# A change to a kernel

A Trainium2 kernel in raw Bass. Each change is traced through the code before it is run; then its result is given, and at the end why.

## The inputs

From the reference program:

~~~python
kernel_name = 'mk_prb_d1_jaxref_r4_4f3c0f'
~~~

The reference program's inputs, by name, type and shape:

~~~text
L0_attn_x: float32 [8, 1024, 256]
L0_attn_Wq: float32 [256, 256]
L0_attn_Wk: float32 [256, 256]
L0_attn_Wv: float32 [256, 256]
L0_attn_Eq: float32 [129, 16]
L0_attn_Ek: float32 [129, 16]
L0_attn_Ev: float32 [129, 16]
L0_ffn_w_router: float32 [256, 8]
L0_ffn_wi: float32 [8, 256, 1024]
L0_ffn_wo: float32 [8, 1024, 256]
~~~

## The kernel

This version passes the check below. Parts that the changes do not touch are left out, as marked.

~~~python
from contextlib import ExitStack
import concourse.bass as bass
import concourse.mybir as mybir
import numpy as np
F32, BF16 = mybir.dt.float32, mybir.dt.bfloat16
ALU, ACT, AX = mybir.AluOpType, mybir.ActivationFunctionType, mybir.AxisListType
P = 128
B, S, D = 8, 1024, 256
H, HD = 16, 16
NT = S // P
DH = D // P
E, CAP, F = 8, 128, 1024
FT = F // P
MAXD = 64
NH = B * H
GH = 4
NG = NH // GH
SLOTS = 6
# ... lines 19 to 24 stand in the diff
EPS = 1e-5
Q_SLOTS = (0, 0, 0, 1, 1, 2)
K_SLOTS = (2, 0, 1, 0, 1, 0)
Q128, Q0, K128, K0 = range(4)
def ge(eng, s, value):
    if not (isinstance(value, int) and value <= 0):
        eng.wait_ge(s, value)
def turns(eng, n, body):
    body(0)
    with eng.Fori(1, n) as k:
        body(k)
def dram(nc, name, shape, dt, kind="Internal"):
    return nc.dram_tensor(name, shape, dt, kind=kind).ap()
class Scratch:
    def __init__(self, nc):
        self.opnd = dram(nc, "opnd", (4, SLOTS, B, D, S), BF16)
        self.vals = dram(nc, "vals", (NH, P, NT, 2, VW), F32)
        self.pos = dram(nc, "pos", (B, P, NT * E), F32)
# ... lines 43 to 49 stand in the diff
        self.skew = dram(nc, "skew", (4, P, NT, 2 * P), F32)
        self.prow = dram(nc, "prow", (8, P, WIN), F32)
def tables_phase(nc, sem, i, scr):
    with ExitStack() as ctx:
        sb = lambda n, s, d=F32: ctx.enter_context(nc.sbuf_tensor(n, s, d))
        NX, NU = P + 1, 3 * P
        ekx, eqx = sb("t_ekx", [KR, NX]), sb("t_eqx", [KR, NX])
        equ = sb("t_equ", [KR, NU])
        cols = sb("t_cols", [KR, 4])
        evx, ev128, ev0 = sb("t_evx", [P, HD]), sb("t_ev128", [P, HD]), sb("t_ev0", [P, HD])
# ... lines 60 to 71 left out
        tv = sb("t_tv", [P, 2, VW])
        zero = sb("t_zero", [P, NT * 2 * P])
        pc = ctx.enter_context(nc.psum_tensor("t_pc", [P, 512], F32))
        loaded, zeroed, prod_ready, const_ready = sem("t_loaded"), sem("t_zeroed"), sem("t_prod"), sem("t_const")
        tables_ready, stored = sem("t_ready"), sem("t_stored")
        with nc.Block() as block:
            @block.sync
            def _(sp):
                for dst, src in ((ekx, i["ekx"]), (eqx, i["eqx"]), (equ, i["equ"]), (cols, i["eqk_cols"][0:KR]),
                                 (evx, i["evx"]), (ev128, i["ev_rows"][:, 0, 0:HD]), (ev0, i["ev_rows"][:, 1, 0:HD]),
# ... lines 82 to 84 left out
                for n in range(4):
                    sp.dma_start(scr.skew[n].rearrange("p t n -> p (t n)"), zero[:]).then_inc(stored, 16)
                sp.wait_ge(tables_ready, 1)
                sp.dma_start(scr.tabq[0:KR, :], outq[:]).then_inc(stored, 16)
                sp.dma_start(scr.tabq[KR:QR, :].rearrange("(a r) n -> a r n", a=1), cpart[:]).then_inc(stored, 16)
                sp.dma_start(scr.tabk.rearrange("c k n -> k c n"), outk[:].rearrange("k (c n) -> k c n", c=2)).then_inc(stored, 16)
                sp.dma_start(scr.tabv.rearrange("c p n -> p c n"), tv[:]).then_inc(stored, 16)
                sp.wait_ge(stored, 16 * 8)
            @block.tensor
            def _(pe):
                pe.wait_ge(prod_ready, 1)
                nc.tensor.matmul(pc[0:1, 0:NX], ones[0:HD, :], prod[0:HD, :], start=True, stop=True).then_inc(const_ready, 1)
            @block.vector
            def _(dve):
# ... lines 99 to 103 left out
                dve.drain()
# ... lines 105 to 111 left out
                dve.drain()
# ... lines 113 to 116 left out
                dve.drain()
                v.tensor_tensor(prod[:, 0:P], prod[:, 0:P], tq[:, 0:P], ALU.mult)
                v.tensor_tensor(prod[:, P:NX], negd[:], diff[:, 1:2], ALU.mult).then_inc(prod_ready, 1)
                def split(src, n, marks3, out):
                    dve.drain()
                    v.tensor_copy(hi[:, 0:n], src)
                    dve.drain()
                    v.tensor_tensor(rest[:, 0:n], src, hi[:, 0:n], ALU.subtract)
                    dve.drain()
                    v.tensor_copy(mid[:, 0:n], rest[:, 0:n])
                    dve.drain()
                    v.tensor_tensor(lo[:, 0:n], rest[:, 0:n], mid[:, 0:n], ALU.subtract)
                    v.tensor_scalar(mix[:, 0:n], hi[:, 0:n], marks3[:, 0:1], None, ALU.mult)
                    dve.drain()
                    v.scalar_tensor_tensor(rest[:, 0:n], mid[:, 0:n], marks3[:, 1:2], mix[:, 0:n], ALU.mult, ALU.add)
                    dve.drain()
# ... lines 133 to 137 left out
                dve.drain()
                v.tensor_copy(cpart[:, 0, :], crow[:])
                dve.drain()
                v.tensor_tensor(crest[:], crow[:], cpart[:, 0, :], ALU.subtract)
                dve.drain()
                v.tensor_copy(cpart[:, 1, :], crest[:])
                dve.drain()
                v.tensor_tensor(cpart[:, 2, :], crest[:], cpart[:, 1, :], ALU.subtract)
                dve.drain()
                dve.sem_inc(tables_ready, 1)
def tokens_phase(nc, sem, i, scr):
    with ExitStack() as ctx:
        sb = lambda n, s, d=F32: ctx.enter_context(nc.sbuf_tensor(n, s, d))
        xt, xn = sb("a_x", [P, NT, D]), sb("a_xn", [P, NT, D])
# ... lines 152 to 154 left out
        ident = sb("a_ident", [P, P])
# ... lines 156 to 166 left out
        lmax, lsub, lexp, prob = (sb(f"a_{n}", [P, NT, E]) for n in ("lmax", "lsub", "lexp", "prob"))
# ... lines 168 to 182 left out
        lg_done, lsub_ready, exp_ready = (sem(f"a_{n}") for n in ("lg", "lsubr", "expr"))
# ... lines 184 to 191 left out
        with nc.Block() as block:
            @block.sync
            def _(sp):
# ... lines 195 to 203 left out
                def body(b):
# ... lines 205 to 209 left out
                    sp.dma_start(scr.pos[b], pos[:]).then_inc(pos_out, 16)
                    sp.dma_start(scr.prob[b], prob[:].rearrange("p t e -> p (t e)")).then_inc(pos_out, 16)
# ... lines 212 to 214 left out
                    for u, (_, op, h) in enumerate(units):
                        ge(sp, lo_ready, NUN * b + u + 1)
                        sp.sem_inc(carrier, 1)
                        for c in range(2):
                            dst = scr.opnd[op + c].rearrange("s b e n -> b e s n")[b, h * P:(h + 1) * P]
                            slots = Q_SLOTS if op == Q128 else K_SLOTS
                            for part, src in enumerate((hi, mid, lo)):
                                at = [s for s in range(SLOTS) if slots[s] == part]
                                step = at[1] - at[0] if len(at) > 1 else 1
                                sp.dma_start(dst[:, at[0]:at[-1] + 1:step, :],
                                             src[:, c:c + 1, :].to_broadcast([P, len(at), S])).then_inc(parts_out, 16)
# ... lines 226 to 230 left out
                sp.wait_ge(pos_out, 32 * B)
                sp.wait_ge(vals_out, 16 * B)
                sp.wait_ge(parts_out, 96 * NUN * B)
                sp.wait_ge(ein_out, 32 * B)
            @block.tensor
            def _(pe):
# ... lines 237 to 239 left out
                def body(b):
                    ge(pe, xn_ready, b + 1)
                    ge(pe, in_evac, 4 * b)
                    for h in range(DH):
                        for half in range(2):
                            for n in range(4):
                                last = t.transpose(big[2 * h + half][:, n * P:(n + 1) * P],
                                                   xn[:, 4 * half + n, h * P:(h + 1) * P], ident[:])
                            last.then_inc(t_done, 1)
                    ge(pe, t_evac, 4 * (b + 1))
                    ge(pe, pos_ready, b)
                    for n in range(NT):
                        for h in range(DH):
                            last = t.matmul(prt[:, n * E:(n + 1) * E], xnT[:, h, n * P:(n + 1) * P], wr[:, h, :],
                                            start=h == 0, stop=h == DH - 1)
                    last.then_inc(lg_done, 1)
                    for n in range(NT):
# ... lines 257 to 260 left out
                        for h in range(DH):
                            last = t.matmul(pproj[n % 2][:, 0:D], xnT[:, h, n * P:(n + 1) * P], wv[:, h, :],
                                            start=h == 0, stop=h == DH - 1)
                        last.then_inc(v_done, 1)
                    for u, (w, _, eh) in enumerate(units):
# ... lines 266 to 269 left out
                        for half in range(2):
                            for h in range(DH):
                                last = t.matmul(pproj[half][:], w[:, h, eh * P:(eh + 1) * P],
                                                xnT[:, h, half * 512:(half + 1) * 512], start=h == 0, stop=h == DH - 1)
                        last.then_inc(pr_done, 1)
                        if u == 0:
# ... lines 276 to 278 left out
                            for k in range(2 * NT - 1):
                                n = 2 * NT - 1 - k
                                last = t.matmul(prt[:, (k + 1) * E:2 * NT * E], tri[:, P:2 * P],
                                                pickb[:, k:k + 1, :].to_broadcast([P, n, E]),
                                                start=False, stop=k == 2 * NT - 2)
                            last.then_inc(rank_done, 1)
                    for n in range(NT):
                        ge(pe, disp_ready, NT * b + n + 1)
                        for h in range(DH):
                            for half in range(2):
                                last = t.matmul(big[2 * h + half][:], xn[:, n, h * P:(h + 1) * P],
                                                disp[:, n % 2, half * 512:(half + 1) * 512],
                                                start=n == 0, stop=n == NT - 1)
                        last.then_inc(disp_used, 1)
                turns(pe, B, body)
            @block.scalar
            def _(act):
                a = nc.scalar
                def body(b):
                    ge(act, var_ready, b + 1)
                    a.activation(std[:], std[:], ACT.Sqrt).then_inc(std_ready, 1)
                    for k in range(4):
                        ge(act, t_done, 4 * b + k + 1)
                        a.copy(xnT[:, k // 2, (k % 2) * 512:(k % 2 + 1) * 512], big[k][:]).then_inc(t_evac, 1)
                    ge(act, lsub_ready, b + 1)
                    a.activation(lexp[:], lsub[:], ACT.Exp).then_inc(exp_ready, 1)
                    for u in range(NUN):
                        ge(act, proj_ready, NUN * b + u + 1)
                        ge(act, parts_out, 96 * (NUN * b + u))
                        a.copy(hi[:], proj[:]).then_inc(hi_ready, 1)
                        ge(act, rest_ready, NUN * b + u + 1)
                        a.copy(mid[:], rest[:]).then_inc(mid_ready, 1)
                    ge(act, ein_out, 32 * b)
                    ge(act, disp_used, NT * (b + 1))
                    for k in range(4):
                        a.copy(ein[:, k // 2, (k % 2) * 512:(k % 2 + 1) * 512], big[k][:]).then_inc(in_evac, 1)
# ... lines 315 to 325 left out
            def _(dve):
# ... lines 327 to 330 left out
                row = lambda ap: ap[:].rearrange("p (t a) -> p t a", a=1).to_broadcast([P, NT, E])
                ie = iota_e[:].rearrange("p (t e) -> p t e", e=E)
                def body(b):
# ... lines 334 to 336 left out
                    dve.drain()
                    for n in range(NT):
                        v.bn_aggr(mv[:, n, :], stats[:, n, :])
                    dve.drain()
                    v.tensor_scalar(std[:], mv[:, :, 1], EPS, None, ALU.add).then_inc(var_ready, 1)
                    ge(dve, std_ready, b + 1)
                    v.reciprocal(rstd[:], std[:])
                    dve.drain()
# ... lines 345 to 350 left out
                    lg = prt[:, 0:NT * E].rearrange("p (t e) -> p t e", e=E)
                    v.tensor_reduce(red[:], lg, AX.X, ALU.max)
                    dve.drain()
                    v.tensor_tensor(lsub[:], lg, row(red), ALU.subtract).then_inc(lsub_ready, 1)
                    ge(dve, exp_ready, b + 1)
                    v.tensor_reduce(rsum[:], lexp[:], AX.X, ALU.add)
                    dve.drain()
                    v.reciprocal(rsum[:], rsum[:])
                    dve.drain()
                    ge(dve, pos_out, 32 * b)
                    v.tensor_tensor(prob[:], lexp[:], row(rsum), ALU.mult)
                    dve.drain()
                    for k in range(2):
                        src = prob if k == 0 else left
                        v.tensor_reduce(red[:], src[:], AX.X, ALU.max)
                        dve.drain()
                        v.tensor_tensor(same[:], src[:], row(red), ALU.is_equal)
                        dve.drain()
                        v.scalar_tensor_tensor(cand[:], same[:], -float(E), ie, ALU.mult, ALU.add)
                        dve.drain()
                        v.tensor_reduce(red[:], cand[:], AX.X, ALU.min)
                        dve.drain()
                        v.tensor_scalar(red[:], red[:], float(E), None, ALU.add)
                        dve.drain()
                        v.tensor_tensor(pick[:, k], ie, row(red), ALU.is_equal)
                        dve.drain()
                        if k == 0:
                            v.scalar_tensor_tensor(left[:], pick[:, 0], -4.0, prob[:], ALU.mult, ALU.add)
                            dve.drain()
# ... lines 380 to 388 left out
                    for u, (_, op, _) in enumerate(units):
# ... lines 390 to 399 left out
                        if u == 1:
# ... lines 401 to 403 left out
                            dve.drain()
                            v.scalar_tensor_tensor(pos[:], prk[:, 0, :], -1.0, prk[:, 1, :], ALU.add, ALU.add).then_inc(pos_ready, 1)
                    dve.drain()
# ... lines 407 to 414 left out
def experts_phase(nc, sem, i, scr):
    GC = B * CAP
    with ExitStack() as ctx:
        sb = lambda n, s, d=F32: ctx.enter_context(nc.sbuf_tensor(n, s, d))
# ... lines 419 to 423 left out
        ph = [ctx.enter_context(nc.psum_tensor(f"e_ph{n}", [P, 512], F32)) for n in range(4)]
        po = [ctx.enter_context(nc.psum_tensor(f"e_po{n}", [P, 512], F32)) for n in range(4)]
        e_in = [sem("e_in0"), sem("e_in1")]
        h_done, h_ready, o_done, o_ready, res_out = (sem(f"e_{n}") for n in ("hd", "hr", "od", "or", "ro"))
        UH, UO = 2 * FT, B
        with nc.Block() as block:
            @block.sync
            def _(sp):
                def load(e, s):
                    for h in range(DH):
                        sp.dma_start(wi[s][:, h, :], i["wi"][e, h * P:(h + 1) * P, :]).then_inc(e_in[s], 16)
                        sp.dma_start(xin[s][:, h, :], scr.ein[e, h].rearrange("p b c -> p (b c)")).then_inc(e_in[s], 16)
# ... lines 436 to 440 left out
                def store(e):
                    ge(sp, o_ready, UO * (e + 1))
                    sp.dma_start(scr.eout.rearrange("b c e d -> e c b d")[e], res[:]).then_inc(res_out, 16)
# ... lines 444 to 452 left out
            def _(pe):
                t = nc.tensor
                def body(pair):
                    for s in range(2):
                        e = 2 * pair + s
                        ge(pe, e_in[s], 96 * (pair + 1))
                        for f in range(FT):
                            for half in range(2):
                                k = 2 * f + half
                                if k >= 4:
                                    ge(pe, h_ready, UH * e + k - 3)
                                for h in range(DH):
                                    last = t.matmul(ph[k % 4][:], wi[s][:, h, f * P:(f + 1) * P],
                                                    xin[s][:, h, half * 512:(half + 1) * 512],
                                                    start=h == 0, stop=h == DH - 1)
                                last.then_inc(h_done, 1)
                        ge(pe, h_ready, UH * (e + 1))
                        for g in range(B):
                            ge(pe, o_ready, UO * e + max(0, g - 3))
                            for f in range(FT):
                                last = t.matmul(po[g % 4][:, 0:D], hid[:, f, g * CAP:(g + 1) * CAP], wo[s][:, f, :],
                                                start=f == 0, stop=f == FT - 1)
                            last.then_inc(o_done, 1)
# ... lines 476 to 483 left out
                                             ACT.Gelu_apprx_tanh).then_inc(h_ready, 1)
                turns(act, E, body)
            @block.vector
            def _(dve):
                def body(e):
                    ge(dve, res_out, 16 * e)
                    for g in range(B):
# ... lines 491 to 499 stand in the diff
RQ_W = 16
NCH = WIN // RQ_W
def attend_phase(nc, sem, i, scr):
    with ExitStack() as ctx:
        sb = lambda n, s, d=F32: ctx.enter_context(nc.sbuf_tensor(n, s, d))
        k128 = sb("d_k128", [KR, 2, GH, S + 2 * PAD], BF16)
        q128 = sb("d_q128", [QR, 2, GH, S], BF16)
        k0, q0 = sb("d_k0", [KR, 2, S], BF16), sb("d_q0", [KR, 2, S], BF16)
        vals = sb("d_vals", [P, 2, NT, 2, VW])
# ... lines 509 to 526 stand in the diff
        group_in = sem("d_group_in")
        head_in = [sem(f"d_head_in{n}") for n in range(2)]
        val_in = [sem(f"d_val_in{n}") for n in range(2)]
        ql_done, ql_ready = sem("d_ql_done"), sem("d_ql_ready")
        skew_out = [sem(f"d_skew_out{n}") for n in range(GH)]
        skew_in = sem("d_skew_in")
        rq_done, band_ready = sem("d_rq_done"), sem("d_band_ready")
        lg_done, lg_added, max_ready, prob_ready = (sem(f"d_{n}") for n in ("lgd", "lga", "maxr", "probr"))
        tp_done, tp_read, near_done, near_read = (sem(f"d_{n}") for n in ("tpd", "tpr", "neard", "nearr"))
        win_out = [sem(f"d_win_out{n}") for n in range(NR)]
        near_in = [sem(f"d_near_in{n}") for n in range(NR)]
        far_ready, pv_done, out_ready = (sem(f"d_{n}") for n in ("farr", "pvd", "outr"))
        out_stored = [sem(f"d_out_stored{n}") for n in range(2)]
        const_loads = [(ident[:], i["ident"]), (qmask[:], i["qmask"]), (fmask[:], i["fmask"]), (tabq[:], scr.tabq),
                       (tabk[:], scr.tabk.rearrange("c k n -> k c n")), (tabv[:], scr.tabv.rearrange("c p n -> p c n"))]
        def window(t):
            a, z = max(0, t * P - PAD), min(S, t * P + P + PAD)
            return a, z, a - (t * P - PAD)
        def opnd_rows(op, g, j):
            return bass.AP(scr.opnd.tensor, op * SLOTS * B * D * S + (GH * g + j) * (HD * S),
                           [[B * D * S, SLOTS], [S, HD], [1, S]])
        def over_groups(eng, main, prefetch):
            for n in range(ST):
# ... lines 550 to 563 stand in the diff
        with nc.Block() as block:
            @block.sync
            def _(sp):
                def load_group(g, par):
                    for j in range(GH):
                        sp.dma_start(q128[0:KR, par, j, :], opnd_rows(Q128, g, j)).then_inc(group_in, 16)
                        sp.dma_start(k128[:, par, j, PAD:PAD + S], opnd_rows(K128, g, j)).then_inc(group_in, 16)
# ... lines 571 to 573 left out
                def load_vals(g, j):
                    sp.dma_start(vals[:, j % 2].rearrange("p t c n -> p (t c n)"),
                                 scr.vals.rearrange("g p t c n -> g p (t c n)")[GH * g + j]).then_inc(val_in[j % 2], 16)
                def prefetch(g, n, par):
                    if n == 0:
                        ge(sp, lg_done, ST * (g - 1))
                        load_group(g, par)
                    for j in range(GH):
                        at = -(-NT * (j + 1) // QL_PER_STEP) + 1
                        if n == at:
                            sp.wait_ge(ql_ready, QL_STEPS * g + at - 1)
                            sp.dma_start(scr.skew[j][:, :, 0:P], qlin[:, j % 2]).then_inc(skew_out[j], 16)
                        if n == at + 1:
                            ge(sp, lg_added, ST * (g - 1))
                            sp.wait_ge(skew_out[j], 16 * (g + 1))
                            for k in range(4):
                                src = bass.AP(scr.skew.tensor, (j * P + 32 * k) * NT * 2 * P,
# ... lines 591 to 612 stand in the diff
                        sp.wait_ge(win_out[k % NR], 16 * (ST // NR * g + k // NR + 1))
# ... lines 614 to 624 stand in the diff
                load_vals(0, 0)
# ... lines 626 to 632 stand in the diff
                def prefetch(g, n, par):
                    tiles = range(QL_PER_STEP * n, min(ST, QL_PER_STEP * (n + 1)))
                    k = n - RQ_FROM
                    if tiles or 0 <= k < NCH:
                        ge(pe, ql_ready, QL_STEPS * g + min(n, QL_STEPS))
                        ge(pe, band_ready, NCH * g + max(0, k))
                    if n == 0:
                        pe.wait_ge(group_in, 2 * GH * 16 * (g + 1))
                    for q in tiles:
                        last = t.matmul(ql[:, q % QL_PER_STEP, :], q128[:, par, q // NT, (q % NT) * P:(q % NT + 1) * P], tabq[:],
                                        start=True, stop=True)
                    if tiles:
                        last.then_inc(ql_done, 1)
                    if 0 <= k < NCH:
                        for a in range(RQ_W):
                            w = RQ_W * k + a
                            keys = k128[:, par].rearrange("k h (t c) -> k h t c", c=P)[:, :, w // P:w // P + NT, w % P]
# ... lines 650 to 656 stand in the diff
                            pe.wait_ge(head_in[j % 2], 32 * (2 * g + j // 2 + 1))
                        ge(pe, prob_ready, ST * g + n - 1)
                        split = row * P + PAD
                        for a, z in ((0, min(split, 512)), (512, split), (split, 512), (max(split, 512), S)):
                            if z > a:
                                base0 = a >= split
                                q = q0[:, j % 2, :] if base0 else q128[0:KR, par, j, :]
                                keys = k0[:, j % 2, a:z] if base0 else k128[:, par, j, PAD + a:PAD + z]
                                last = t.matmul(lg[n % 2][:, a:z], q[:, row * P:(row + 1) * P], keys, start=True, stop=True)
                        last.then_inc(lg_done, 1)
                    k = lag(g, n, LT)
                    if k is not None:
                        pe.wait_ge(prob_ready, ST * g + k + 1)
                        for half in range(2):
                            ge(pe, tp_read, 2 * (ST * g + k) + half - 1)
                            if half == 0:
                                ge(pe, near_read, ST * g + k - 2)
                            for a in range(4):
                                c0 = PAD + (4 * half + a) * P
                                last = t.transpose(tp[half][:, a * P:(a + 1) * P], prob[:, k % NR, c0:c0 + P], ident[:])
# ... lines 677 to 698 stand in the diff
                over_groups(pe, main, prefetch)
# ... lines 700 to 734 stand in the diff
                        else:
                            ge(pool, far_ready, ST * g + k)
                            p.tensor_tensor(farm[:], probT[:, slot, row - 1:row + 1, :], fmask[:], ALU.mult)
                            pool.drain()
                            p.tensor_tensor(far[:, slot, :], farm[:, 0, :], farm[:, 1, :], ALU.add).then_inc(far_ready, 1)
                pool.wait_ge(consts, 16 * len(const_loads))
                over_groups(pool, main, lambda g, n, par: None)
            @block.vector
            def _(dve):
                v = nc.vector
                def prefetch(g, n, par):
# ... lines 746 to 748 left out
                    for q in tiles:
                        j, row = q // NT, q % NT
                        if row == 0:
                            ge(dve, skew_out[(j - 2) % GH], 16 * (g + 1) if j >= 2 else 16 * g)
                        ins = v.scalar_tensor_tensor(qlin[:, j % 2, row, :], qmask[:], ql[:, q % QL_PER_STEP, P:P + 1],
                                                     ql[:, q % QL_PER_STEP, 0:P], ALU.mult, ALU.add)
                    if tiles:
                        ins.then_inc(ql_ready, 1)
                    k = n - RQ_FROM
                    if 0 <= k < NCH:
                        if k == 0:
                            dve.wait_ge(skew_in, 16 * 4 * GH * (g + 1))
# ... lines 761 to 767 stand in the diff
                        a, z, at = window(n % NT)
                        dve.wait_ge(lg_done, ST * g + n + 1)
                        v.tensor_tensor(lg[n % 2][:, a:z], lg[n % 2][:, a:z],
# ... lines 771 to 790 stand in the diff
                over_groups(dve, main, prefetch)
# ... lines 792 to 805 stand in the diff
        stored = sem("c_stored")
        with nc.Block() as block:
            @block.sync
            def _(sp):
# ... lines 810 to 820 stand in the diff
                load(1, 1)
                def store(b, s):
                    sp.wait_ge(res_ready, NT * (b + 1))
                    sp.dma_start(y.rearrange("b (t p) d -> b p t d", p=P)[b], res[:, s]).then_inc(stored, 16)
                def body(pair):
                    for s in range(2):
                        store(2 * pair + s, s)
                        load(2 * pair + s + 2, s)
                turns(sp, B // 2 - 1, body)
                store(B - 2, 0)
                store(B - 1, 1)
                sp.wait_ge(stored, 16 * B)
            @block.tensor
            def _(pe):
                t = nc.tensor
                pe.wait_ge(consts, 32)
# ... lines 837 to 843 stand in the diff
                                bank = tp[2 * (n % 2) + half]
                                if n >= 2:
                                    ge(pe, tp_read, 2 * (NT * b + n - 2) + half + 1)
                                for a in range(4):
                                    last = t.transpose(bank[:, a * P:(a + 1) * P], comb[:, n % 2, 4 * half + a, :], ident[:])
                                last.then_inc(tp_done, 1)
                            ge(pe, tp_read, 2 * (NT * b + n + 1))
                            ge(pe, res_ready, NT * b + max(0, n - 1))
                            for e in range(E):
                                last = t.matmul(po[n % 2][:, 0:D], combT[:, n % 2, e, :], eo[:, s, e * D:(e + 1) * D],
                                                start=e == 0, stop=e == E - 1)
                            last.then_inc(o_done, 1)
                turns(pe, B // 2, body)
            @block.scalar
            def _(act):
                def body(b):
                    for n in range(NT):
                        for half in range(2):
                            ge(act, tp_done, 2 * (NT * b + n) + half + 1)
                            if half == 0:
                                ge(act, o_done, NT * b + max(0, n - 1))
                            nc.scalar.copy(combT[:, n % 2, 4 * half:4 * half + 4, :].rearrange("p a c -> p (a c)"),
                                           tp[2 * (n % 2) + half][:]).then_inc(tp_read, 1)
                turns(act, B, body)
            @block.vector
            def _(dve):
                v = nc.vector
                dve.wait_ge(consts, 32)
# ... lines 872 to 882 stand in the diff
                            for e in range(E):
                                k = n * E + e
                                ins = v.tensor_scalar(comb[:, n % 2, e, :], iota_c[:], pos[:, s, k:k + 1],
                                                      prob[:, s, k:k + 1], ALU.is_equal, ALU.mult)
                            ins.then_inc(comb_ready, 1)
                        spread(0)
                        for n in range(NT):
# ... lines 890 to 892 left out
                            v.tensor_tensor(res[:, s, n, :], po[n % 2][:, 0:D], base[:, s, n, :], ALU.add).then_inc(res_ready, 1)
                turns(dve, B // 2, body)
def build(nc, ins, y, upto=5):
    with ExitStack() as ctx:
        sem = lambda name: ctx.enter_context(nc.semaphore(name))
        scr = Scratch(nc)
        tables_phase(nc, sem, ins, scr)
        tokens_phase(nc, sem, ins, scr)
        if upto > 2:
            experts_phase(nc, sem, ins, scr)
        if upto > 3:
            attend_phase(nc, sem, ins, scr)
        if upto > 4:
            combine_phase(nc, sem, ins, scr, y)
def layouts(x, Wq, Wk, Wv, Eq, Ek, Ev, wr, wi, wo):
# ... lines 908 to 912 left out
    head_rows = lambda a: np.tile(a, H)
# ... lines 914 to 949 left out
~~~

## The check

Each version is built for the chip and then run in the instruction-level simulator with its race detector on. The run must end, and the outputs must be finite and agree with the reference within bounds. A version can fail by a data race, a semaphore race, a deadlock, NaN or inf, wrong values, a read of memory that it has not written, or a refusal by the build. The simulator fills memory that was never written with NaN and refuses most reads of bytes that still belong to an earlier tile.

## Change 1, to the kernel above

~~~diff
--- before.py
+++ after.py
@@ -19,6 +19,9 @@
 KR = SLOTS * HD
 QR = KR + 3
 VW = HD + 1
+QD = 4
+CG = P // QD
+NQH = NT // QD
 WIN = 2 * P
 PAD = 64
 SCALE = 1.0 / HD ** 0.5
@@ -43,7 +46,7 @@
         self.prob = dram(nc, "prob", (B, P, NT * E), F32)
         self.ein = dram(nc, "ein", (E, DH, P, B, CAP), F32)
         self.eout = dram(nc, "eout", (B, CAP, E, D), F32)
-        self.attn = dram(nc, "attn", (NH, P, NT * HD), F32)
+        self.attn = dram(nc, "attn", (NH, NQH, P, P), F32)
         self.tabq = dram(nc, "tabq", (QR, P + 1), BF16)
         self.tabk = dram(nc, "tabk", (2, KR, 3 * P), BF16)
         self.tabv = dram(nc, "tabv", (2, P, VW), F32)
@@ -491,9 +494,13 @@
                         ge(dve, o_done, UO * e + g + 1)
                         nc.vector.tensor_copy(res[:, g, :], po[g % 4][:, 0:D]).then_inc(o_ready, 1)
                 turns(dve, E, body)
-LT, LU, LP = 2, 4, 5
+LE, LT, LU, LP = 1, 3, 5, 7
 NR = 4
+NP = 2 * QD
 ST = GH * NT
+NQ = ST // QD
+END = ST + LP + 1
+QUAD_STEPS = ((0, 1, 2), (3, 4, "far"), (5, 6), (7, "near"))
 QL_PER_STEP = 3
 QL_STEPS = -(-ST // QL_PER_STEP)
 RQ_FROM = 14
@@ -509,18 +516,17 @@
         band = sb("d_band", [P, 2, GH, NT, WIN])
         qlin = sb("d_qlin", [P, 2, NT, P])
         prob = sb("d_prob", [P, NR, S + 2 * PAD])
-        probT = sb("d_probT", [P, NR, NT, P])
-        farm, far = sb("d_farm", [P, 2, P]), sb("d_far", [P, NR, P])
-        near, nearT = sb("d_near", [P, NR, P]), sb("d_nearT", [P, 2, P])
+        probT = sb("d_probT", [P, NP, NT, P])
+        farm, far = sb("d_farm", [P, 2, P]), sb("d_far", [P, NP, P])
+        near, nearT = sb("d_near", [P, NR, P]), sb("d_nearT", [P, NP, P])
         nmax = sb("d_nmax", [P, NR])
-        rz, out = sb("d_rz", [P, 2, NT]), sb("d_out", [P, 2, NT, HD])
+        out = sb("d_out", [P, 2, P])
         ident, qmask, fmask = sb("d_ident", [P, P]), sb("d_qmask", [P, P]), sb("d_fmask", [P, 2, P])
         tabq, tabk, tabv = sb("d_tabq", [QR, P + 1], BF16), sb("d_tabk", [KR, 2, 3 * P], BF16), sb("d_tabv", [P, 2, VW])
         lg = [ctx.enter_context(nc.psum_tensor(f"d_lg{n}", [P, S], F32)) for n in range(2)]
         tp = [ctx.enter_context(nc.psum_tensor(f"d_tp{n}", [P, 512], F32)) for n in range(2)]
         po = ctx.enter_context(nc.psum_tensor("d_po", [P, 512], F32))
         pk = ctx.enter_context(nc.psum_tensor("d_pk", [P, 512], F32))
-        o = po[:, 0:NT * VW].rearrange("p (t v) -> p t v", t=NT)
         ql = pk[:, 0:QL_PER_STEP * (P + 1)].rearrange("p (k x) -> p k x", k=QL_PER_STEP)
         consts, cleared = sem("d_consts"), sem("d_cleared")
         carrier = sem("d_carrier")
@@ -550,14 +556,14 @@
                 prefetch(0, n, 0)
             def steps(g, par):
                 for n in range(ST):
-                    main(g, n, par, ST)
+                    main(g, n, par)
                     prefetch(g + 1, n, 1 - par)
             steps(0, 0)
             with eng.Fori(0, (NG - 2) // 2) as pair:
                 steps(2 * pair + 1, 1)
                 steps(2 * pair + 2, 0)
-            for n in range(ST + LP + 2):
-                main(NG - 1, n, 1, ST + LP + 2)
+            for n in range(END):
+                main(NG - 1, n, 1)
         def lag(g, n, by):
             k = n - by
             return None if k >= ST or (isinstance(g, int) and g == 0 and k < 0) else k
@@ -591,22 +597,24 @@
                                               [[NT * 2 * P - 1, 32], [2 * P, NT], [1, P + 32]])
                                 sp.dma_start(band[32 * k:32 * k + 32, par, j, :, 32 * k:32 * k + P + 32],
                                              src).then_inc(skew_in, 16)
-                def main(g, n, par, end):
+                def main(g, n, par):
                     j = n // NT
-                    if n < ST and n % NT == 0 and not (end > ST and j == GH - 1):
+                    more = n < ST and not (isinstance(g, int) and g == NG - 1 and j == GH - 1)
+                    if more and n % NT == 0:
                         ge(sp, lg_done, ST * g + n)
                         load_head(g + (j + 1) // GH, (j + 1) % GH)
-                    if n < ST and n % NT == LP and not (end > ST and j == GH - 1):
-                        ge(sp, pv_done, ST * g + NT * j)
+                    if more and n % NT == LP:
+                        ge(sp, pv_done, NQ * g + NQH * j)
                         load_vals(g + (j + 1) // GH, (j + 1) % GH)
-                    if n < ST:
-                        if not (isinstance(g, int) and g == 0 and n < NT):
-                            sp.wait_ge(near_in[n % NR], 16 * (ST // NR * g + n // NR - 1))
+                    k = lag(g, n, LE)
+                    if k is not None:
+                        if not (isinstance(g, int) and g == 0 and k < NT):
+                            sp.wait_ge(near_in[k % NR], 16 * (ST // NR * g + k // NR - 1))
                             sp.sem_inc(carrier, 1)
-                        sp.wait_ge(prob_ready, ST * g + n + 1)
-                        sp.dma_start(scr.prow[n % NT], prob[:, n % NR, (n % NT) * P:(n % NT) * P + WIN]
-                                     ).then_inc(win_out[n % NR], 16)
-                    k = lag(g, n, 1)
+                        sp.wait_ge(prob_ready, ST * g + k + 1)
+                        sp.dma_start(scr.prow[k % NT], prob[:, k % NR, (k % NT) * P:(k % NT) * P + WIN]
+                                     ).then_inc(win_out[k % NR], 16)
+                    k = lag(g, n, LE + 1)
                     if k is not None:
                         ge(sp, near_done, ST * g + k - NR + 1)
                         sp.sem_inc(carrier, 1)
@@ -614,11 +622,12 @@
                         src = bass.AP(scr.prow.tensor, (k % NT) * P * WIN, [[WIN + 1, P], [1, P]])
                         sp.dma_start(near[:, k % NR, :], src).then_inc(near_in[k % NR], 16)
                     k = lag(g, n, LP + 1)
-                    if k is not None and k % NT == NT - 1:
-                        sp.wait_ge(out_ready, GH * g + k // NT + 1)
+                    if k is not None and k % QD == QD - 1:
+                        q = k // QD
+                        sp.wait_ge(out_ready, NQ * g + q + 1)
                         sp.sem_inc(carrier, 1)
-                        sp.dma_start(scr.attn[GH * g + k // NT], out[:, (k // NT) % 2].rearrange("p t d -> p (t d)")
-                                     ).then_inc(out_stored[(k // NT) % 2], 16)
+                        sp.dma_start(scr.attn.rearrange("h q p l -> (h q) p l")[NQ * g + q], out[:, q % 2]
+                                     ).then_inc(out_stored[q % 2], 16)
                 for dst, src in const_loads:
                     sp.dma_start(dst, src).then_inc(consts, 16)
                 load_head(0, 0)
@@ -626,7 +635,7 @@
                 sp.wait_ge(cleared, 1)
                 over_groups(sp, main, prefetch)
                 for k in range(2):
-                    sp.wait_ge(out_stored[k], 16 * NH // 2)
+                    sp.wait_ge(out_stored[k], 16 * NG * NQ // 2)
             @block.tensor
             def _(pe):
                 t = nc.tensor
@@ -650,7 +659,7 @@
                             last = t.matmul(pk[:, a * GH * NT:(a + 1) * GH * NT], tabk[:, w // P, WIN - w:WIN - w + P], keys,
                                             start=True, stop=True)
                         last.then_inc(rq_done, 1)
-                def main(g, n, par, end):
+                def main(g, n, par):
                     if n < ST:
                         j, row = n // NT, n % NT
                         if row == 0:
@@ -677,22 +686,37 @@
                             last.then_inc(tp_done, 1)
                     k = lag(g, n, LP)
                     if k is not None:
-                        row, hd = k % NT, k // NT
-                        if row == 0:
-                            ge(pe, out_ready, GH * g + hd)
-                            pe.wait_ge(val_in[hd % 2], 16 * (2 * g + hd // 2 + 1))
-                        pe.wait_ge(tp_read, 2 * (ST * g + k + 1))
-                        for a in range(NT):
-                            t.matmul(o[:, row, :], probT[:, k % NR, a, :], vals[:, hd % 2, a, 0 if a <= row - 2 else 1, :],
-                                     start=a == 0, stop=False)
-                        pe.wait_ge(far_ready, ST * g + k + 1)
-                        t.matmul(o[:, row, :], far[:, k % NR, :], tabv[:, 1, :], start=False, stop=False)
-                        pe.wait_ge(near_read, ST * g + k + 1)
-                        t.matmul(o[:, row, :], nearT[:, k % 2, :], tabv[:, 0, :], start=False, stop=True).then_inc(pv_done, 1)
+                        q, at = k // QD, k % QD
+                        hd = q // NQH
+                        if at == 0:
+                            ge(pe, out_ready, NQ * g + q)
+                            if q % NQH == 0:
+                                pe.wait_ge(val_in[hd % 2], 16 * (2 * g + hd // 2 + 1))
+                            pe.wait_ge(tp_read, 2 * (ST * g + QD * (q + 1)))
+                        for what in QUAD_STEPS[at]:
+                            if what == "far":
+                                pe.wait_ge(far_ready, ST * g + QD * (q + 1))
+                            if what == "near":
+                                pe.wait_ge(near_read, ST * g + QD * (q + 1))
+                            for c in range(QD):
+                                tile = QD * q + c
+                                if what == "far":
+                                    table, probs = tabv[:, 1, :], far[:, tile % NP, :]
+                                elif what == "near":
+                                    table, probs = tabv[:, 0, :], nearT[:, tile % NP, :]
+                                else:
+                                    base = 0 if what <= tile % NT - 2 else 1
+                                    table, probs = vals[:, hd % 2, what, base, :], probT[:, tile % NP, what, :]
+                                last = t.matmul(po[CG * c:CG * c + VW, 0:P], table, probs,
+                                                start=what == 0, stop=what == "near")
+                        if at == QD - 1:
+                            last.then_inc(pv_done, 1)
                     k = lag(g, n, LU)
                     if k is not None:
                         pe.wait_ge(near_in[k % NR], 16 * (ST // NR * g + k // NR + 1))
                         pe.wait_ge(tp_read, 2 * (ST * g + min(n - LT, ST - 1)) + 1)
+                        if n - LT >= ST:
+                            pe.wait_ge(near_read, ST * g + k)
                         t.transpose(tp[0][:, 0:P], near[:, k % NR, :], ident[:]).then_inc(near_done, 1)
                 pe.wait_ge(consts, 16 * len(const_loads))
                 pe.wait_ge(cleared, 1)
@@ -700,35 +724,41 @@
             @block.scalar
             def _(act):
                 a = nc.scalar
-                def main(g, n, par, end):
+                def main(g, n, par):
+                    k = lag(g, n, LE)
+                    if k is not None:
+                        ge(act, tp_done, 2 * (ST * g + k - NR + 1))
+                        ge(act, win_out[k % NR], 16 * (ST // NR * g + k // NR))
+                        act.wait_ge(max_ready, ST * g + k + 1)
+                        a.activation(prob[:, k % NR, PAD:PAD + S], lg[k % 2][:], ACT.Exp,
+                                     bias=nmax[:, k % NR:k % NR + 1]).then_inc(prob_ready, 1)
                     k = lag(g, n, LT)
                     if k is not None:
-                        ge(act, pv_done, ST * g + k - NR + 1)
+                        ge(act, pv_done, NQ * g + k // QD - 1)
                         for half in range(2):
                             act.wait_ge(tp_done, 2 * (ST * g + k) + half + 1)
-                            a.copy(probT[:, k % NR, 4 * half:4 * half + 4, :].rearrange("p a c -> p (a c)"),
+                            a.copy(probT[:, k % NP, 4 * half:4 * half + 4, :].rearrange("p a c -> p (a c)"),
                                    tp[half][:]).then_inc(tp_read, 1)
-                    if n < ST:
-                        ge(act, tp_done, 2 * (ST * g + n - NR + 1))
-                        ge(act, win_out[n % NR], 16 * (ST // NR * g + n // NR))
-                        act.wait_ge(max_ready, ST * g + n + 1)
-                        a.activation(prob[:, n % NR, PAD:PAD + S], lg[n % 2][:], ACT.Exp,
-                                     bias=nmax[:, n % NR:n % NR + 1]).then_inc(prob_ready, 1)
                     k = lag(g, n, LU)
                     if k is not None:
-                        ge(act, pv_done, ST * g + k - 1)
                         act.wait_ge(near_done, ST * g + k + 1)
-                        a.copy(nearT[:, k % 2, :], tp[0][:, 0:P]).then_inc(near_read, 1)
+                        a.copy(nearT[:, k % NP, :], tp[0][:, 0:P]).then_inc(near_read, 1)
+                    k = lag(g, n, LP)
+                    if k is not None and k % QD == QD - 1:
+                        q = k // QD
+                        ge(act, out_stored[q % 2], 16 * (NQ // 2 * g + q // 2))
+                        act.wait_ge(pv_done, NQ * g + q + 1)
+                        a.copy(out[:, q % 2], po[:, 0:P]).then_inc(out_ready, 1)
                 act.wait_ge(cleared, 1)
                 over_groups(act, main, lambda g, n, par: None)
             @block.gpsimd
             def _(pool):
                 p = nc.gpsimd
-                def main(g, n, par, end):
+                def main(g, n, par):
                     k = lag(g, n, LT)
                     if k is not None:
-                        row, slot = k % NT, k % NR
-                        ge(pool, pv_done, ST * g + k - NR + 1)
+                        row, slot = k % NT, k % NP
+                        ge(pool, pv_done, NQ * g + k // QD - 1)
                         pool.wait_ge(tp_read, 2 * (ST * g + k + 1))
                         if row == 0:
                             p.tensor_tensor(far[:, slot, :], probT[:, slot, 0, :], fmask[:, 1, :], ALU.mult).then_inc(far_ready, 1)
@@ -761,7 +791,7 @@
                         dve.wait_ge(rq_done, NCH * g + k + 1)
                         dst = band[:, par].rearrange("p h t w -> p (h t) w")[:, :, RQ_W * k:RQ_W * (k + 1)]
                         v.tensor_tensor(dst, pk[:].rearrange("p (w n) -> p n w", w=RQ_W), dst, ALU.add).then_inc(band_ready, 1)
-                def main(g, n, par, end):
+                def main(g, n, par):
                     if n < ST:
                         if n == 0:
                             dve.wait_ge(band_ready, NCH * (g + 1))
@@ -771,20 +801,11 @@
                                         band[:, par, n // NT, n % NT, at:at + z - a], ALU.add).then_inc(lg_added, 1)
                         dve.wait_ge(lg_added, ST * g + n + 1)
                         v.tensor_reduce(nmax[:, n % NR:n % NR + 1], lg[n % 2][:], AX.X, ALU.max, negate=True).then_inc(max_ready, 1)
-                    k = lag(g, n, LP)
-                    if k is not None and k % NT == NT - 1:
-                        hd = k // NT
-                        dve.wait_ge(pv_done, ST * g + k + 1)
-                        ge(dve, out_stored[hd % 2], 16 * (2 * g + hd // 2))
-                        v.reciprocal(rz[:, hd % 2, :], o[:, :, HD])
-                        dve.drain()
-                        v.tensor_tensor(out[:, hd % 2], o[:, :, 0:HD],
-                                        rz[:, hd % 2].rearrange("p (t a) -> p t a", a=1).to_broadcast([P, NT, HD]),
-                                        ALU.mult).then_inc(out_ready, 1)
                 v.memset(k128[:], 0.0)
                 v.memset(q128[:], 1.0)
                 v.memset(prob[:], 0.0)
                 v.memset(band[:], 0.0)
+                v.memset(po[:], 0.0)
                 dve.drain()
                 dve.sem_inc(cleared, 1)
                 dve.wait_ge(consts, 16 * len(const_loads))
@@ -792,14 +813,19 @@
 def combine_phase(nc, sem, i, scr, y):
     with ExitStack() as ctx:
         sb = lambda n, s, d=F32: ctx.enter_context(nc.sbuf_tensor(n, s, d))
-        eo, xt, at = (sb(f"c_{n}", [P, 2, NT * D]) for n in ("eo", "x", "at"))
+        eo, xt = (sb(f"c_{n}", [P, 2, NT * D]) for n in ("eo", "x"))
+        at = sb("c_at", [P, 2, H, NQH, P])
+        rz = sb("c_rz", [P, 2, QD, QD])
         pos, prob = sb("c_pos", [P, 2, NT * E]), sb("c_prob", [P, 2, NT * E])
         iota_c, ident = sb("c_iota_c", [P, CAP]), sb("c_ident", [P, P])
         comb, combT = sb("c_comb", [P, 2, E, CAP]), sb("c_combT", [P, 2, E, P])
         base, res = sb("c_base", [P, 2, NT, D]), sb("c_res", [P, 2, NT, D])
         tp = [ctx.enter_context(nc.psum_tensor(f"c_tp{n}", [P, 512], F32)) for n in range(4)]
         po = [ctx.enter_context(nc.psum_tensor(f"c_po{n}", [P, 512], F32)) for n in range(2)]
+        pa = [ctx.enter_context(nc.psum_tensor(f"c_pa{n}", [P, 512], F32)) for n in range(2)]
         consts = sem("c_consts")
+        NA = H // QD * NQH
+        at_done, at_read = sem("c_atd"), sem("c_atr")
         b_in = [sem("c_in0"), sem("c_in1")]
         base_ready, comb_ready, tp_done, tp_read, o_done, res_ready = (
             sem(f"c_{n}") for n in ("baser", "combr", "tpd", "tpr", "od", "resr"))
@@ -810,11 +836,12 @@
                 def load(b, s):
                     for dst, src in ((eo, scr.eout.rearrange("b c e d -> b c (e d)")), (pos, scr.pos), (prob, scr.prob)):
                         sp.dma_start(dst[:, s], src[b]).then_inc(b_in[s], 16)
+                    for k in range(4):
+                        sp.dma_start(at[:, s, k * H // 4:(k + 1) * H // 4].rearrange("p h q l -> p (h q) l"),
+                                     scr.attn.rearrange("(b k h) q p l -> b k p (h q) l", b=B, k=4)[b, k]).then_inc(b_in[s], 16)
                     for k in range(2):
                         sp.dma_start(xt[:, s, k * NT * D // 2:(k + 1) * NT * D // 2].rearrange("p (t d) -> p t d", d=D),
                                      i["x"].rearrange("b (k t p) d -> b k p t d", k=2, p=P)[b, k]).then_inc(b_in[s], 16)
-                        sp.dma_start(at[:, s, k * NT * D // 2:(k + 1) * NT * D // 2].rearrange("p (h n) -> p h n", h=H // 2),
-                                     scr.attn.rearrange("(b k h) p n -> b k p h n", b=B, k=2)[b, k]).then_inc(b_in[s], 16)
                 sp.dma_start(iota_c[:], i["iota_c"]).then_inc(consts, 16)
                 sp.dma_start(ident[:], i["ident"]).then_inc(consts, 16)
                 load(0, 0)
@@ -837,7 +864,12 @@
                 def body(pair):
                     for s in range(2):
                         b = 2 * pair + s
-                        ge(pe, b_in[s], 112 * (pair + 1))
+                        ge(pe, b_in[s], 144 * (pair + 1))
+                        for u in range(NA):
+                            ge(pe, at_read, NA * b + u - 1 if u >= 2 else NA * b)
+                            for h in range(QD):
+                                last = t.transpose(pa[u % 2][:, h * P:(h + 1) * P], at[:, s, QD * (u // NQH) + h, u % NQH, :], ident[:])
+                            last.then_inc(at_done, 1)
                         for n in range(NT):
                             ge(pe, comb_ready, NT * b + n + 1)
                             for half in range(2):
@@ -872,11 +904,20 @@
                 def body(pair):
                     for s in range(2):
                         b = 2 * pair + s
-                        ge(dve, b_in[s], 112 * (pair + 1))
+                        ge(dve, b_in[s], 144 * (pair + 1))
                         ge(dve, stored, 16 * b)
-                        v.tensor_tensor(base[:, s].rearrange("p t (h d) -> p t h d", h=H),
-                                        xt[:, s].rearrange("p (t h d) -> p t h d", t=NT, h=H),
-                                        at[:, s].rearrange("p (h t d) -> p t h d", h=H, t=NT), ALU.add)
+                        for u in range(NA):
+                            ge(dve, at_done, NA * b + u + 1)
+                            sums = pa[u % 2][:].rearrange("p (h t c) -> p h t c", h=QD, t=QD)
+                            v.reciprocal(rz[:, u % 2], sums[:, :, :, HD])
+                            dve.drain()
+                            hc, qd = u // NQH, u % NQH
+                            v.tensor_tensor(base[:, s, QD * qd:QD * (qd + 1), QD * HD * hc:QD * HD * (hc + 1)].rearrange("p t (h d) -> p h t d", h=QD),
+                                            sums[:, :, :, 0:HD],
+                                            rz[:, u % 2].rearrange("p h (t a) -> p h t a", a=1).to_broadcast([P, QD, QD, HD]),
+                                            ALU.mult).then_inc(at_read, 1)
+                        dve.drain()
+                        v.tensor_tensor(base[:, s].rearrange("p t d -> p (t d)"), base[:, s].rearrange("p t d -> p (t d)"), xt[:, s], ALU.add)
                         dve.drain()
                         def spread(n):
                             ge(dve, tp_done, 2 * (NT * b + max(0, n - 1)))
~~~

### Trace

1. Hunks in order.
 - Constants: QD=4, CG=32, NQH=2, LE/LT/LU/LP=1/3/5/7, NP=8, NQ=8, END=40, QUAD_STEPS.
 - DRAM `attn` becomes (128, 2, 128, 128).
 - Attend buffers: `probT`, `far`, `nearT` get 8 slots; `out` is [P,2,P]; `rz` and the view `o` go.
 - SP: the window DMA moves to lag 1, the near load to lag 2, values at `n % NT == 7`, the store per quad.
 - PE: values become stationary, outputs go to `po[32c:32c+17, 0:128]`, `pv_done` counts quads, and a tail wait on `near_read` is added.
 - ACT: exp at lag 1, slots mod 8, and it now evacuates `po`. Pool: slots mod 8. DVE: the normalisation goes and `po` is memset.
 - Combine: `at` is [P,2,16,2,128], new PSUM `pa`, semaphores `at_done` and `at_read`, and the loads count 144.

2. Space. The printed attend buffers rise mainly by 16384 B for `probT`. Band 65536, probT 32768, k128 18432, prob 18432, q128 16384 and the rest come to about 186.4 kB, against about 208 KiB usable. In combine, `at` is 2*16*2*128*4 = 32768 B, in a total near 115 KiB. Combine PSUM is 4+2+2 = 8 banks; attend is 4+2+1+1 = 8. Both fit exactly.

3. Are the new matmuls legal? `t.matmul(po[CG*c:CG*c+VW, 0:P], table, probs, ...)`: table is [128,17], probs is [128,128], so the output is [17,128] in one bank. Starts are 0, 32, 64 and 96; the Trainium skill (TensorE: Matmul & The Clock Gate) gives the output's start partition as the column tile, at exactly these values. All are fp32 in SBUF. The operands agree in their 128 contraction rows.

4. Four groups are open together in one bank. Does the `start` of c=1 destroy c=0? The Trainium skill (PSUM — Partial Sum Buffer) bounds the clear to the bank times the quadrants written, and 17 rows from 32c stay in one quadrant. `what == 0` starts each once, and QUAD_STEPS covers 0..7, far and near once each. Interleaved transposes go to `tp`, another bank. No group loses its sum.

5. ACT copies `po[:, 0:P]` on all 128 partitions, while matmuls write only 17 of each 32. Are rows 17..31 unwritten? `v.memset(po[:], 0.0)` precedes `dve.drain()` and `cleared`, on which PE and ACT both wait. The gaps hold 0, and combine never uses those columns.

6. `po` reuse. PE at `at == 0` waits `out_ready >= 8g+q`; ACT increments after copying each quad. q=0 at n=7 needs nothing; q=1 at n=11 needs 1, produced at ACT step 10; q=7 at n=35 needs 7. ACT waits `pv_done >= 8g+q+1`, incremented on the last near matmul at n=4q+10, the same step. Since PE matmuls complete in order, that increment covers all four tiles. For g≥1 at n=3, k=-4 gives q=-1, which is quad 7 of the previous group: consistent.

7. `probT` slots. Tile k replaces k-8, whose quad is k//4-2, so the count needed is k//4-1: exactly `NQ*g + k//QD - 1`. k=8 needs 1, reached at PE step 10; ACT writes it at step 11. Pool's read of the old tile is covered because PE waits `far_ready` before that quad ends. `far` has the same wait in Pool.

8. `nearT` lost its own `pv_done` wait. Does anything cover the slot? In the same ACT step, tile n-3 = k+2 has already waited (k+2)//4-1, at least as strong. In the tail the last such wait, for tile 31, is 6, and tile 31 of near needs 31//4-1 = 6. Covered by queue order on ACT's own earlier wait.

9. `prob` and `lg`. Exp of tile k waits `tp_done >= 2(k-3)` and `win_out[k%4]` for k-4, so its slot is free. PE writes lg tile n after `prob_ready >= n-1`, which means tile n-2 was read. `nmax` slot n%4 is rewritten after `lg_done` n+1, itself after exp n-2. These close.

10. `tp[0]` is shared by transposes and near. Before tile k=n-3, the latest near is n-6=k-3; `near_read >= k-2` covers it. Near at n waits `tp_read >= 2(n-3)+1`. For n=35 and 36 no transposes precede, so near 30 and 31 would overwrite near 29 and 30; the new `pe.wait_ge(near_read, ST * g + k)` supplies those. The tail is ordered.

11. Deadlock question: ACT now does exp n-1 before copying tile n-3, and PE's near at n waits for that copy. Exp n-1 needs DVE main n-1, `tp_done` of tile n-5 (PE step n-2) and `win_out` of n-5 (SP step n-4), nothing from PE step n. Quad start n=4q+7 needs tile 4q+3 copied, at ACT step 4q+6. Far needs Pool step 4q+6 at PE 4q+8; near 4q+3 is read at ACT 4q+8 and wanted at 4q+10. SP at n=8j+7 needs quad 2j-1, PE step 8j+6, whose near load was SP step 8j+1. SP step 13 issues skew loads before its block at 15. Every wait points backward.

12. SP rings. `prow[k%8]` waits near of k-8: count k//4-1 on `near_in[k%4]`, matching. Near's reload waits `near_done >= k-3`. The values load for head j+1 waits quads through 2j-1, the last readers of that slot. Stores use `out[q%2]`; ACT waits q//2 earlier stores in the group, and DRAM row 8g+q equals 2*(4g+hd)+q%2. SP's last store is k=31 at n=39, within END=40; the final waits ask 16*32*8/2 per slot. No shared semaphore has two unordered stores.

13. Combine loads: 3+4+2 = 9 DMAs, 144 on `b_in[s]`. `"(b k h) q p l -> b k p (h q) l"` uses 8*4*4 = 128 heads and gives [128,8,128], as does the destination. A reload of `at[s]` follows `res_ready` of the batch, after DVE consumed `at_done`, so PE's reads are over.

14. Combine transposes: NA=8. Unit u fills `pa[u%2]`; u=2 waits 8b+1, u=7 waits 8b+6, u<2 waits 8b. Partition 32c+v becomes column h*128+32c+v, and `p (h t c)` reads t=c, c=v, so index 16 is the sum. Unit u=5 has hc=2, qd=1: tokens 4..7, columns 128..191, right for heads 8..11. DVE drains between `reciprocal` and its use, and before the in-place add with `xt`. Output strides (16, 256, 1) make three free dimensions, within the three 3-D patterns of the Trainium skill's page on DVE scalar operands; PSUM supplies only one tensor input.

15. Normalising after storage gives the same quotient as before. Some DVE waits are left out. The riskiest new access is ACT's full-height read of `po`, closed by the memset before `cleared` and by `pv_done`/`out_ready`. No fault stands; some residue remains in builder checks on the 96-partition output. The forecast is a pass.

Verdict before the run: it passes the check (chance of passing: 82 in 100).

### Result

The version passed the check.

## Why change 1 passed

A near version failed with a data race:

~~~text
PsumBankConflict: PSUM bank conflict (core 0): PE WRITE(d_tp0) and the earlier Activation READ(d_tp0) both use PSUM bank 4, partitions 0-31, and nothing orders them: the earlier instruction is Activation instruction #4622 and engine PE is only synchronized with Activation instructions through #4621.
Prior Instruction I-12138 : ACT TensorCopy wait:S[d_neard]>=1023 out=[dt.float32@d_nearT_set+768:[[1024, 128], [1, 128]]] in=[dt.float32@d_tp0_set:[[512, 128], [1, 128]]]  update:S[d_nearr]++1
[cut]
~~~

From that version to this one (the hunks that bear on the fault; 6 others are left out):

~~~diff
--- before.py
+++ after.py
@@ -495,5 +495,5 @@
                         nc.vector.tensor_copy(res[:, g, :], po[g % 4][:, 0:D]).then_inc(o_ready, 1)
                 turns(dve, E, body)
-LT, LU, LP = 2, 4, 6
+LE, LT, LU, LP = 1, 3, 5, 7
 NR = 4
 NP = 2 * QD
@@ -715,4 +716,6 @@
                         pe.wait_ge(near_in[k % NR], 16 * (ST // NR * g + k // NR + 1))
                         pe.wait_ge(tp_read, 2 * (ST * g + min(n - LT, ST - 1)) + 1)
+                        if n - LT >= ST:
+                            pe.wait_ge(near_read, ST * g + k)
                         t.transpose(tp[0][:, 0:P], near[:, k % NR, :], ident[:]).then_inc(near_done, 1)
                 pe.wait_ge(consts, 16 * len(const_loads))
~~~

The likeliest place to break was `tp[0]` in the tail. Chunk transposes and near transposes share it, and a chunk transpose waits `near_read`. Once `n - LT >= ST` no chunk transpose runs, so that wait disappears. The remaining one, `tp_read` clamped by `min(n - LT, ST - 1)`, concerns only chunk copies.

The near version had only those. Its message names the ACT copy that waits `d_neard >= 1023`: 1023 = 32*31+30+1, so group 31, near tile 30. Its output offset 768 is `nearT` slot 6, which is 30 % 8. The PE write is likely near tile 31, at n=35 with `LU` 4. PE was synchronized through #4621, by queue order likely the copy of quad 6 out of `po`. PE waits for that at quad 7's start through `out_ready`, and that wait also covered tile 29.

In this version, near tile 31 comes at n=36, and `pe.wait_ge(near_read, ST * g + k)` asks 992+31 = 1023 copies, which includes tile 30. The rule comes from the message: unordered accesses of two different engines to one bank and partitions conflict. The PSUM page adds that a TensorE write meeting a ScalarE access in one bank and quadrant raises `PSUM_COLLISION` on trn2. The pass itself shows nothing about the chip.

The trace in hindsight. The forecast was right, and step 10 decided it: it found the tail without chunk transposes and the line that orders it. One claim there is too wide: "near 30 and 31 would overwrite near 29 and 30; the new `pe.wait_ge(near_read, ST * g + k)` supplies those". At n=35 the quad block runs first with k=28 and waits `out_ready >= 8g+7`. ACT makes that increment at its step 34, after copying near tile 29. So tile 30's write was already ordered, and only tile 31 at n=36 needs the new line. The other recounted numbers hold: 186.4 kB, 9 loads making 144, and `nearT` needing 6 for tile 31. Step 14's "tokens 4..7" are token tiles 4..7, since that axis of `base` counts `NT` tiles of 128 tokens. Step 15 ranked the `po` read as riskiest, but the near version's run points at `tp[0]`. Its builder doubt about the quadrant outputs is settled for the checker.

To carry over. When a software pipeline's stages share a PSUM bank, check the drain steps separately: if one stage has ended, its wait no longer protects the other, so find which printed wait orders each last write after the previous read.
